# A change to a kernel

A Trainium2 kernel in raw Bass. Each change is traced through the code before it is run; then its result is given, and at the end why.

## The inputs

From the reference program:

~~~python
kernel_name = 'mk_early_fusion_d1_tok_img4096_r4_01d379'
~~~

The reference program's inputs, by name, type and shape:

~~~text
x: float32 [4, 128, 64, 2]
txt: float32 [4, 512, 1024]
L0_tok_log_dt: float32 [128]
L0_tok_B: float32 [128, 64, 2]
L0_tok_inv_A_real: float32 [128, 64]
L0_tok_A_imag: float32 [128, 64]
L0_attn_W_in: float32 [4096, 1024]
L0_attn_conv_w: float32 [2048, 4]
L0_attn_conv_b: float32 [2048]
L0_attn_Wx: float32 [96, 2048]
L0_attn_dt_ln_w: float32 [64]
L0_attn_b_ln_w: float32 [16]
L0_attn_c_ln_w: float32 [16]
L0_attn_Wdt: float32 [2048, 64]
L0_attn_dt_bias: float32 [2048]
L0_attn_A: float32 [2048, 16]
L0_attn_D_param: float32 [2048]
L0_attn_W_out: float32 [1024, 2048]
L0_ffn_A_w: float32 [512, 1024]
L0_ffn_B_w: float32 [1024, 512]
L0_ffn_Wq_w: float32 [16, 1024]
L0_ffn_keys: float32 [64, 16]
~~~

## The kernel

This version passes the check below. Parts that the changes do not touch are left out, as marked.

~~~python
import numpy as np
from contextlib import ExitStack
import concourse.bass as bass
from concourse import mybir
P = 128
F32 = mybir.dt.float32
F32R = mybir.dt.float32r
ALU = mybir.AluOpType
ACT = mybir.ActivationFunctionType
AX = mybir.AxisListType.X
B = 4
HS, NS = 128, 64
L = 1024
KC = L // P
TOK = 640
TT = TOK // P
HALF = TOK // 2
D = 2048
DC = D // P
N = 16
R = 64
RBC = R + 2 * N
TAPS = 4
E = 64
RANK = 8
RD = 16
BN = E * RANK
MC = BN // P
NA, NB1, NB2 = 16, 8, 8
NV = NA + NB1 + NB2
TWO_PI_HI = 6.28125
TWO_PI_MID = 0.0019350051879882812
TWO_PI_LO = 2 * np.pi - TWO_PI_HI - TWO_PI_MID
ROUND = 1.5 * 2.0 ** 23
PI_MAX = 3.1415925
LN_EPS = 1e-5
RMS_EPS = 1e-6
def tokens_part(nc, a, sem):
    with ExitStack() as ctx:
        sb = lambda name, shape: ctx.enter_context(nc.sbuf_tensor(name, shape, F32))
# ... lines 41 to 56 left out
        ps = [ctx.enter_context(nc.psum_tensor(f"t_ps{g}", [P, 8, 64], F32)) for g in range(8)]
# ... lines 58 to 67 left out
        def _(sp):
            n = 0
            for half in range(2):
                rows = slice(64 * half, 64 * half + 64)
                for dst, src in ((aim, a["aimT"]), (iar, a["iarT"]), (br, a["brT"]), (bi, a["biT"])):
                    sp.dma_start(dst[rows, :], src).then_inc(ld, 16)
                sp.dma_start(cr[rows, :, :], a["crT"]).then_inc(ld, 16)
                sp.dma_start(ci[rows, :, :], a["ciT"]).then_inc(ld, 16)
                n += 6
            sp.dma_start(ldt[:, :], a["log_dt"].partition_broadcast(P)).then_inc(ld, 16)
            sp.dma_start(cst[:, :], a["cst"]).then_inc(ld, 16)
            assert n + 2 == 14
            sp.wait_ge(ev, 8)
            for hh in range(2):
                for c in range(B):
                    p0 = 64 * hh + NA * c
                    dst = a["h_all"][c, 64 * hh:64 * hh + 64, :].rearrange("h (a b) -> a h b", a=NA)
                    sp.dma_start(dst, kout[p0:p0 + NA, :, :]).then_inc(st, 16)
            for c in range(B):
                sp.dma_start(a["h_all"][c, P:TOK, :], a["txt"][c]).then_inc(st, 16)
            sp.wait_ge(st, 16 * 12)
# ... lines 89 to 92 left out
        def _(act):
            act.wait_ge(ld, 16 * 14)
            act.activation(small["dt"][:], ldt[:], ACT.Exp).then_inc(ac, 1)
            act.activation(small["are"][:], iar[:], ACT.Exp).then_inc(ac, 1)
            act.wait_ge(dv, marks_mag)
            act.activation(mag[:], mag[:], ACT.Exp).then_inc(ac, 1)
            for x, (t, m) in enumerate(((own, marks_arg[0]), (swp, marks_arg[1]))):
                act.wait_ge(dv, m)
                act.activation(t[:], t[:], ACT.Sin).then_inc(ac, 1)
# ... lines 102 to 187 left out
        def _(pe):
            pe.wait_ge(dv, marks["w"])
            for g in range(8):
                for x in range(8):
                    for hh in range(2):
                        h = 64 * hh + 8 * g + x
                        last = pe.matmul(ps[g][64 * hh:64 * hh + 64, x, :], w[:, h, :], e2[:, h, :],
                                         start=True, stop=True)
                last.then_inc(mm, 1)
CREDIT = 4
DMA = 16
RING_A, RING_U, RING_C = 4, 2, 3
SHARE = 4
def done(count):
    return count + CREDIT
def stored(count):
    return DMA * count + DMA
def over_chunks(eng, body):
    with eng.Fori(0, DC // 2 - 1) as c2:
        for place in range(2):
            body(2 * c2 + place, place, c2, False)
    for place in range(2):
        body(DC - 2 + place, place, DC // 2 - 1, place == 1)
def newton_step(dve, v, r, t, eps, counter, at):
    dve.scalar_tensor_tensor(out=t, in0=v, scalar=eps, in1=r, op0=ALU.add, op1=ALU.mult).then_inc(counter, 1)
    dve.wait_ge(counter, done(at + 1))
    dve.tensor_tensor(t, t, r, ALU.mult).then_inc(counter, 1)
    dve.wait_ge(counter, done(at + 2))
    dve.tensor_scalar(t, t, -0.5, 1.5, ALU.mult, ALU.add).then_inc(counter, 1)
    dve.wait_ge(counter, done(at + 3))
    dve.tensor_tensor(r, r, t, ALU.mult).then_inc(counter, 1)
    dve.wait_ge(counter, done(at + 4))
def row(t, i):
    return t[bass.ds(i, 1)].squeeze(0)
def mixer_part(nc, a, sem):
    with ExitStack() as ctx:
        sb = lambda name, shape: ctx.enter_context(nc.sbuf_tensor(name, shape, F32))
        pair = lambda name: [sem(f"{name}{x}") for x in range(2)]
        b_bc, c_bc = sb("b_bc", [P, N, TOK]), sb("c_bc", [P, N, TOK])
        xnT = sb("xnT", [P, 2, KC, TOK])
        decay = sb("decay", [P, RING_A, TOK])
# ... lines 229 to 245 left out
        conv_b, dt_bias, d_par = (vec[:, DC * x:DC * x + DC] for x in range(3))
        ln_w = sb("ln_w", [P, RBC])
        ident = sb("ident_sb", [P, P])
        h_t = sb("h_t", [P, 2, L])
        stats = sb("stats", [P, 2, 2, 6])
        mv = sb("mv", [P, 4])
        ssm = sb("ssm", [P, TT, RBC])
        ssm_ms = sb("ssm_ms", [P, 3, TT])
        ssm_r = sb("ssm_r", [P, 3, TT])
        ssm_t = sb("ssm_t", [P, 3, TT])
        inv_count = sb("inv_count", [P, 3, TT])
        consts = sb("consts", [P, 3])
        zero = sb("zero", [1, P])
        bank_pair = lambda name: ctx.enter_context(nc.psum_tensor(name, [P, 2, 512], F32))
        y_ps, g0, state_ps = bank_pair("y_ps"), bank_pair("g0"), bank_pair("state_ps")
        state = state_ps[:].rearrange("p x t -> p (x t)")[:, 0:TOK]
        g1 = ctx.enter_context(nc.psum_tensor("g1", [P, 512], F32))
        ssm_ps = ctx.enter_context(nc.psum_tensor("ssm_ps", [P, 512], F32))
        cst_ld, ht_ld, bc_st = sem("cst_ld"), pair("ht_ld"), sem("bc_st")
        wu_ld, wg_ld, wdt_ld, uy_ld = pair("wu_ld"), pair("wg_ld"), pair("wdt_ld"), pair("uy_ld")
        bc_ld = [sem(f"bc_ld{g}") for g in range(4)]
        u_st, y_st = sem("u_st"), sem("y_st")
        names = ("setup ln_bn ln_stat ln_root ln_newton ln_xn ln_tr ln_cp u_mm u_raw u_tap u_conv u_sig u_act wx_mm "
                 "rms_dve rms_root ssm_tr ssm_cp dl_mm dl_act dl_add du_ok g_mm g_act g_sig "
                 "exp_ok drive_ok drive_own scan_ok prod_ok sum_ok y_half y_gate y_ok").split()
        counters = [sem(n) for n in names]
        (setup, ln_bn, ln_stat, ln_root, ln_newton, ln_xn, ln_tr, ln_cp, u_mm, u_raw, u_tap, u_conv, u_sig, u_act, wx_mm,
         rms_dve, rms_root, ssm_tr, ssm_cp, dl_mm, dl_act, dl_add, du_ok, g_mm, g_act, g_sig,
         exp_ok, drive_ok, drive_own, scan_ok, prod_ok, sum_ok, y_half, y_gate, y_ok) = counters
        with nc.Block() as credits:
            @credits.gpsimd
            def _(pool):
                for s in counters:
                    pool.sem_inc(s, CREDIT)
                for s in (u_st, y_st):
                    pool.sem_inc(s, DMA)
        block = ctx.enter_context(nc.Block())
        v2 = lambda t: t.rearrange("p (x t) -> p x t", x=2)
        hv = lambda t: t[:, :, 0:HALF]
        half = lambda x: slice(HALF * x, HALF * x + HALF)
        RMS_STEPS = 14
        first_banks = (g0, y_ps)
        def pool_drives(i, n):
            return (N - N // SHARE) * i + n + 1 - (n + 1) // SHARE
        def own_drives(i, n):
            return N // SHARE * i + (n + 1) // SHARE
        @block.sync
        def _(sp):
            for dst, src in ((w_x[:], a["w_x"]), (a_par[:], a["A"]), (conv_w[:], a["conv_w"]),
# ... lines 295 to 300 left out
            def load_wu(c, place, j):
                sp.wait_ge(u_mm, done(j - 1))
                sp.dma_start(w_u[:, place], row(a["w_u"], c)).then_inc(wu_ld[place], DMA)
            def load_slot(c, place, i):
                sp.wait_ge(dl_mm, done(i - 1))
                sp.dma_start(w_dt[:, place], row(a["w_dt"], c)).then_inc(wdt_ld[place], DMA)
                sp.wait_ge(g_mm, done(2 * i - 2))
                sp.dma_start(w_g[:, place], row(a["w_g"], c)).then_inc(wg_ld[place], DMA)
                sp.wait_ge(y_st, stored(i - 1))
                sp.dma_start(u_y[:, place], row(a["u_scr"], i)).then_inc(uy_ld[place], DMA)
            def store_u(j):
                sp.wait_ge(u_act, done(j + 1))
                sp.dma_start(row(a["u_scr"], j), u_new[:]).then_inc(u_st, DMA)
            def store_y(b, c, place, i):
                sp.wait_ge(y_ok, done(i + 1))
                dst = a["y_scr"][TT * b:TT * b + TT, :, bass.ds(c, 1), :].squeeze(2).rearrange("t p k -> p t k")
                sp.dma_start(dst, u_y[:, place].rearrange("p (t k) -> p t k", t=TT)).then_inc(y_st, DMA)
            def broadcast_bc(b):
                sp.wait_ge(ssm_cp, done(2 * (b + 1)))
                sp.dma_start(a["bc_scr"][b], ssmT[R:RBC, :]).then_inc(bc_st, DMA)
                sp.wait_ge(bc_st, DMA * (b + 1))
                for g in range(4):
                    lo, hi = 4 * g, 4 * g + 4
                    k = N * (DC * b - 1) + hi
                    if b:
                        sp.wait_ge(drive_ok, done(pool_drives(DC * b - 1, hi - 1)))
                        sp.wait_ge(prod_ok, done(k))
                    sp.dma_start(b_bc[:, lo:hi, :], a["bc_scr"][b, lo:hi, :].partition_broadcast(P)).then_inc(bc_ld[g], DMA)
                    sp.dma_start(c_bc[:, lo:hi, :],
                                 a["bc_scr"][b, N + lo:N + hi, :].partition_broadcast(P)).then_inc(bc_ld[g], DMA)
            load_wu(0, 0, 0)
            load_wu(1, 1, 1)
            with sp.Fori(0, DC // 2 - 1) as c2:
                for place in range(2):
                    c = 2 * c2 + place
                    load_wu(c + 2, place, c + 2)
                    store_u(c)
            for c in range(DC - 2, DC):
                store_u(c)
            sp.wait_ge(u_st, stored(DC))
            load_slot(0, 0, 0)
            load_wu(0, 0, DC)
            broadcast_bc(0)
            for b in range(B):
                ahead = b + 1 < B
                def slot(c, place, c2, last, b=b, ahead=ahead):
                    i = c + DC * b
                    if not last:
                        load_slot(c + 1, 1 - place, i + 1)
                        if ahead:
                            load_wu(c + 1, 1 - place, i + DC + 1)
                    if ahead:
                        store_u(i + DC)
                    if ahead and last:
                        sp.wait_ge(u_st, stored(DC * (b + 2)))
                        load_slot(0, 0, DC * (b + 1))
                        if b + 2 < B:
                            load_wu(0, 0, DC * (b + 2))
                        broadcast_bc(b + 1)
                    store_y(b, c, place, i)
                over_chunks(sp, slot)
            sp.wait_ge(y_st, stored(DC * B))
        @block.scalar
        def _(act):
            def load_h(b, t):
                act.wait_ge(ln_tr, done(TT * b + t - 1))
                act.dma_start(h_t[:, (TT * b + t) % 2], a["h_all"][b, P * t:P * t + P, :]).then_inc(ht_ld[(TT * b + t) % 2], DMA)
            def root(k):
                act.wait_ge(ln_stat, done(k + 1))
                act.activation(mv[:, 3:4], mv[:, 1:2], ACT.Ln, bias=consts[:, 0:1]).then_inc(ln_root, 1)
                act.wait_ge(ln_root, done(2 * k + 1))
                act.activation(mv[:, 2:3], mv[:, 3:4], ACT.Exp, scale=-0.5).then_inc(ln_root, 1)
            def layer_norm(b):
                load_h(b, 0)
                load_h(b, 1)
                root(TT * b)
                for t in range(TT):
                    k = TT * b + t
                    if t + 1 < TT:
                        root(k + 1)
                    act.wait_ge(ln_tr, done(k + 1))
                    act.copy(xnT[:, b % 2, :, P * t:P * t + P],
                             first_banks[k % 2][:].rearrange("p x (k t) -> p (x k) t", t=P)).then_inc(ln_cp, 1)
                    if t + 2 < TT:
                        load_h(b, t + 2)
            def u_out(c, j, bank):
                act.wait_ge(u_mm, done(j + 1))
                act.wait_ge(u_act, done(j))
                act.copy(v2(raw[:, TAPS - 1:]), hv(bank)).then_inc(u_raw, 1)
                act.wait_ge(wx_mm, done(j))
                act.wait_ge(u_st, stored(j))
                act.activation(v2(u_new[:]), hv(bank), ACT.Identity, bias=conv_b[:, bass.ds(c, 1)],
                               scale=conv_w[:, bass.ds(c * TAPS + TAPS - 1, 1)]).then_inc(u_tap, 1)
            def sigmoid(t, x, counter, at):
                act.activation(t, x, ACT.Exp, scale=-1.0).then_inc(counter, 1)
# ... lines 396 to 398 left out
                act.activation(t, t, ACT.Exp, scale=-1.0).then_inc(counter, 1)
            def u_sigmoid(j):
                act.wait_ge(u_conv, done(3 * j + 3))
                sigmoid(raw[:, TAPS - 1:], u_new[:], u_sig, 3 * j)
            def softplus(step, c, place, i, y_used):
                bias = dt_bias[:, bass.ds(c, 1)]
                if step == 0:
                    act.wait_ge(dl_mm, done(i + 1))
                    act.wait_ge(du_ok, done(i - 1))
                    act.wait_ge(dl_add, done(i))
                    act.wait_ge(y_ok, done(y_used))
                    act.activation(v2(delta[:, place]), hv(g0), ACT.Relu, bias=bias).then_inc(dl_act, 1)
                    act.activation(v2(sp_tmp[:]), hv(g0), ACT.Abs, bias=bias).then_inc(dl_act, 1)
                elif step == 1:
                    act.wait_ge(dl_act, done(4 * i + 2))
                    act.activation(sp_tmp[:], sp_tmp[:], ACT.Exp, scale=-1.0).then_inc(dl_act, 1)
                else:
                    act.wait_ge(dl_act, done(4 * i + 3))
                    act.activation(sp_tmp[:], sp_tmp[:], ACT.Ln, bias=consts[:, 2:3]).then_inc(dl_act, 1)
            def gate(x, i):
                act.wait_ge(g_mm, done(2 * i + x + 1))
                act.wait_ge(y_gate, done(i))
                act.copy(s_gate[:, half(x)], g1[:, 0:HALF]).then_inc(g_act, 1)
            def gate_sigmoid(i, steps):
                act.wait_ge(g_act, done(2 * i + 2))
# ... lines 424 to 430 left out
            def ssm_out(b):
                act.wait_ge(ssm_tr, done(b + 1))
                act.copy(ssmT[:, 0:4 * P], g0[0:RBC, 0, :]).then_inc(ssm_cp, 1)
                act.copy(ssmT[:, 4 * P:], g0[0:RBC, 1, 0:P]).then_inc(ssm_cp, 1)
            act.preload_act_table_set("natural_log_exp_and_others")
            act.wait_ge(setup, done(7))
            act.wait_ge(cst_ld, DMA * 10)
            layer_norm(0)
            with act.Fori(0, DC // 2) as c2:
                for place in range(2):
                    c = 2 * c2 + place
                    u_out(c, c, first_banks[place])
                    u_sigmoid(c)
            ssm_root(0)
            ssm_out(0)
            for b in range(B):
                ahead = b + 1 < B
                for step in range(3):
                    softplus(step, 0, 0, DC * b, DC * b)
                if ahead:
                    layer_norm(b + 1)
                def slot(c, place, c2, last, b=b, ahead=ahead):
                    i = c + DC * b
                    finish = ahead and last
                    for n in range(N):
                        k = N * i + n
                        if n == 0:
                            act.wait_ge(dl_add, done(i + 1))
                        act.wait_ge(scan_ok, done(k - RING_A + 1))
                        act.activation(decay[:, n % RING_A], delta[:, place], ACT.Exp,
                                       scale=a_par[:, bass.ds(c * N + n, 1)]).then_inc(exp_ok, 1)
                        if n == (6 if finish else 8) and ahead:
                            u_out(c, i + DC, g0)
                        if n == (9 if finish else 13):
                            gate(0, i)
                        if 12 <= n < 15 and not last:
                            softplus(n - 12, c + 1, 1 - place, i + 1, i)
                        if n == (11 if finish else 15) and ahead:
                            u_sigmoid(i + DC)
                        if n == 15 and finish:
                            ssm_root(b + 1)
                    gate(1, i)
                    gate_sigmoid(i, i + 1 if last else i + 2)
                    if finish:
                        ssm_out(b + 1)
                over_chunks(act, slot)
        @block.gpsimd
        def _(pool):
            def silu(j):
                pool.wait_ge(u_sig, done(3 * j + 3))
                pool.tensor_tensor(u_new[:], u_new[:], raw[:, TAPS - 1:], ALU.mult).then_inc(u_act, 1)
            with pool.Fori(0, DC) as c:
                silu(c)
            for b in range(B):
                ahead = b + 1 < B
                def slot(c, place, c2, last, b=b, ahead=ahead):
                    i = c + DC * b
                    finish = ahead and last
                    for n in range(N):
                        k = N * i + n
                        if n == 0:
                            pool.wait_ge(du_ok, done(i + 1))
                        if n % 4 == 0:
                            pool.wait_ge(bc_ld[n // 4], 2 * DMA * (b + 1))
                        if n == 12 and finish:
                            silu(i + DC)
                        if n % SHARE == SHARE - 1:
                            continue
                        pool.wait_ge(scan_ok, done(k - RING_U + 1))
                        pool.tensor_tensor(drive[:, n % RING_U], du[:, place], b_bc[:, n], ALU.mult).then_inc(drive_ok, 1)
                    if ahead and not last:
                        silu(i + DC)
                over_chunks(pool, slot)
        @block.vector
        def _(dve):
            def moments(k):
                dve.wait_ge(ht_ld[k % 2], DMA * (k // 2 + 1))
                for x in range(2):
                    dve.bn_stats(stats[:, k % 2, x], h_t[:, k % 2, 512 * x:512 * x + 512]).then_inc(ln_bn, 1)
            def gather(k):
                dve.wait_ge(ln_bn, done(2 * k + 2))
                dve.wait_ge(ln_xn, done(k))
                dve.bn_aggr(mv[:, 0:2], stats[:, k % 2].rearrange("p x s -> p (x s)")).then_inc(ln_stat, 1)
            def layer_norm(b):
                moments(TT * b)
                gather(TT * b)
                for k in range(TT * b, TT * b + TT):
                    more = k + 1 < TT * b + TT
                    if more:
                        moments(k + 1)
                    dve.wait_ge(ln_root, done(2 * k + 2))
                    newton_step(dve, mv[:, 1:2], mv[:, 2:3], mv[:, 3:4], LN_EPS, ln_newton, 4 * k)
                    dve.tensor_scalar(h_t[:, k % 2], h_t[:, k % 2], mv[:, 0:1], mv[:, 2:3],
                                      ALU.subtract, ALU.mult).then_inc(ln_xn, 1)
                    if more:
                        gather(k + 1)
            def conv(s, c, j):
                if s == 0:
                    dve.wait_ge(u_raw, done(j + 1))
                    dve.wait_ge(u_tap, done(j + 1))
                else:
                    dve.wait_ge(u_conv, done(3 * j + s))
                lo = TAPS - 2 - s
                dve.scalar_tensor_tensor(out=u_new[:], in0=raw[:, lo:lo + TOK],
                                         scalar=conv_w[:, bass.ds(c * TAPS + TAPS - 2 - s, 1)], in1=u_new[:],
                                         op0=ALU.mult, op1=ALU.add).then_inc(u_conv, 1)
            def step_size(place, i, uses):
                dve.wait_ge(dl_act, done(4 * i + 4))
                dve.tensor_tensor(delta[:, place], delta[:, place], sp_tmp[:], ALU.add).then_inc(dl_add, 1)
                dve.wait_ge(dl_add, done(i + 1))
                dve.wait_ge(uy_ld[place], DMA * uses)
                dve.tensor_tensor(du[:, place], delta[:, place], u_y[:, place], ALU.mult).then_inc(du_ok, 1)
            parts = ((0, R), (R, R + N), (R + N, RBC))
            def ssm_squares(b):
                at = RMS_STEPS * b
                dve.wait_ge(wx_mm, done(DC * (b + 1)))
                dve.tensor_copy(ssm[:].rearrange("p t r -> p (t r)"), ssm_ps[:, 0:TT * RBC]).then_inc(rms_dve, 1)
                dve.wait_ge(rms_dve, done(at + 1))
                dve.wait_ge(ln_tr, done(TT * (b + 1)))
                sq = h_t[:, 0, 0:TT * RBC].rearrange("p (t r) -> p t r", r=RBC)
                dve.tensor_tensor(sq, ssm[:], ssm[:], ALU.mult).then_inc(rms_dve, 1)
                dve.wait_ge(rms_dve, done(at + 2))
                for x, (lo, hi) in enumerate(parts):
                    dve.tensor_reduce(ssm_ms[:, x], sq[:, :, lo:hi], AX, ALU.add).then_inc(rms_dve, 1)
                dve.wait_ge(rms_dve, done(at + 5))
                dve.tensor_tensor(ssm_ms[:], ssm_ms[:], inv_count[:], ALU.mult).then_inc(rms_dve, 1)
            def ssm_scale(b):
# ... lines 558 to 564 left out
                dve.tensor_tensor(ssm[:], ssm[:], ln_w[:].unsqueeze(1).broadcast_to([P, TT, RBC]), ALU.mult).then_inc(rms_dve, 1)
            dve.memset(consts[:, 0:1], LN_EPS).then_inc(setup, 1)
            dve.memset(consts[:, 1:2], RMS_EPS).then_inc(setup, 1)
            dve.memset(consts[:, 2:3], 1.0).then_inc(setup, 1)
            dve.memset(inv_count[:, 0], 1.0 / R).then_inc(setup, 1)
            dve.memset(inv_count[:, 1:3], 1.0 / N).then_inc(setup, 1)
            dve.memset(zero[:], 0.0).then_inc(setup, 1)
            dve.memset(raw[:, 0:TAPS - 1], 0.0).then_inc(setup, 1)
            dve.wait_ge(cst_ld, DMA * 10)
            dve.wait_ge(setup, done(7))
            layer_norm(0)
            with dve.Fori(0, DC // 2) as c2:
                for place in range(2):
                    for s in range(TAPS - 1):
                        conv(s, 2 * c2 + place, 2 * c2 + place)
            ssm_squares(0)
            ssm_scale(0)
            for b in range(B):
                ahead = b + 1 < B
                step_size(0, DC * b, DC // 2 * b + 1)
                if ahead:
                    layer_norm(b + 1)
                def slot(c, place, c2, last, b=b, ahead=ahead):
                    i = c + DC * b
                    finish = ahead and last
                    def product(n):
                        k = N * i + n
                        dve.wait_ge(scan_ok, done(k + 1))
                        dve.wait_ge(sum_ok, done(k - RING_C + 1))
                        dve.tensor_tensor(prod[:, n % RING_C], state, c_bc[:, n], ALU.mult).then_inc(prod_ok, 1)
                    for n in range(N):
                        k = N * i + n
                        s0 = n - (6 if finish else 9)
                        if 0 <= s0 < 3 and ahead:
                            conv(s0, c, i + DC)
                        if n == 13 and finish:
                            ssm_squares(b + 1)
                        if n == 15 and finish:
                            ssm_scale(b + 1)
                        if n == 15 and not last:
                            step_size(1 - place, i + 1, c2 + (DC // 2 * b + 1 + place))
                        if n % 4 == 0:
                            dve.wait_ge(bc_ld[n // 4], 2 * DMA * (b + 1))
                        own = n % SHARE == SHARE - 1
                        if own:
                            dve.tensor_tensor(drive[:, n % RING_U], du[:, place], b_bc[:, n], ALU.mult).then_inc(drive_own, 1)
                        if n:
                            product(n - 1)
                        if own:
                            dve.wait_ge(drive_own, done(own_drives(i, n)))
                        else:
                            dve.wait_ge(drive_ok, done(pool_drives(i, n)))
                        dve.wait_ge(exp_ok, done(k + 1))
                        dve.wait_ge(prod_ok, done(k))
                        dve.tensor_tensor_scan(state, decay[:, n % RING_A], drive[:, n % RING_U], 0.0,
                                               ALU.mult, ALU.add).then_inc(scan_ok, 1)
                    product(N - 1)
                    dve.wait_ge(sum_ok, done(N * i + N))
                    dve.scalar_tensor_tensor(out=v2(u_y[:, place]), in0=v2(u_y[:, place]), scalar=d_par[:, bass.ds(c, 1)],
                                             in1=hv(y_ps), op0=ALU.mult, op1=ALU.add).then_inc(y_half, 1)
                    dve.wait_ge(y_half, done(i + 1))
                    dve.wait_ge(g_act, done(2 * i + 2))
                    dve.tensor_tensor(u_y[:, place], u_y[:, place], s_gate[:], ALU.mult).then_inc(y_gate, 1)
                    dve.wait_ge(y_gate, done(i + 1))
                    dve.wait_ge(g_sig, done(3 * i + 3))
                    dve.tensor_tensor(u_y[:, place], u_y[:, place], sp_tmp[:], ALU.mult).then_inc(y_ok, 1)
                over_chunks(dve, slot)
        @block.tensor
        def _(pe):
            def layer_norm(b):
                for t in range(TT):
                    k = TT * b + t
                    bank = first_banks[k % 2]
                    pe.wait_ge(ln_xn, done(k + 1))
                    pe.wait_ge(ln_cp, done(k - 1))
                    if t == 0 and b:
                        pe.wait_ge(dl_act, done(4 * DC * (b - 1) + 4))
                        pe.wait_ge(y_half, done(DC * (b - 1)))
                    for m in range(KC):
                        last = pe.transpose(bank[:, m // 4, P * (m % 4):P * (m % 4) + P], h_t[:, k % 2, P * m:P * m + P], ident[:])
                    last.then_inc(ln_tr, 1)
            def u_step(m, place, bank, xn):
                for x in range(2):
                    last = pe.matmul(bank[:, x, 0:HALF], w_u[:, place, m, :], xnT[:, xn, m, half(x)],
                                     start=(m == 0), stop=(m == KC - 1))
                if m == KC - 1:
                    last.then_inc(u_mm, 1)
            def u_first(place, c, uses):
                pe.wait_ge(wu_ld[place], DMA * uses)
                pe.wait_ge(u_tap, done(c - 1))
                for m in range(KC):
                    u_step(m, place, first_banks[place], 0)
            def gate_step(s, place, xn):
# ... lines 658 to 661 left out
                if m == KC - 1:
                    last.then_inc(g_mm, 1)
            def clear_ssm():
                pe.matmul(ssm_ps[:, 0:TT * RBC], zero[:], w_x[0:1, 0:TT * RBC], start=True, stop=False, skip_group_check=True)
            def wx(c, j):
                pe.wait_ge(u_act, done(j + 1))
                for t in range(TT):
                    last = pe.matmul(ssm_ps[:, RBC * t:RBC * t + RBC], u_new[:, P * t:P * t + P], w_x[:, bass.ds(c * RBC, RBC)],
                                     start=False, stop=False, skip_group_check=True)
                last.then_inc(wx_mm, 1)
            def ssm_transpose(b):
                pe.wait_ge(rms_dve, done(RMS_STEPS * (b + 1)))
                pe.wait_ge(u_tap, done(DC * (b + 1)))
                for t in range(TT):
                    last = pe.transpose(g0[0:RBC, t // 4, P * (t % 4):P * (t % 4) + P], ssm[:, t, :], ident[:])
                last.then_inc(ssm_tr, 1)
            def step_product(place, i, uses):
                pe.wait_ge(wdt_ld[place], DMA * uses)
                for x in range(2):
                    last = pe.matmul(g0[:, x, 0:HALF], w_dt[:, place, :], ssmT[0:R, half(x)], start=True, stop=True)
                last.then_inc(dl_mm, 1)
            pe.wait_ge(cst_ld, DMA * 10)
            pe.wait_ge(setup, done(7))
            layer_norm(0)
            clear_ssm()
            pe.wait_ge(ln_cp, done(TT))
            u_first(0, 0, 1)
            with pe.Fori(0, DC // 2 - 1) as c2:
                for place in range(2):
                    u_first(1 - place, 2 * c2 + place + 1, c2 + 1 + place)
                    wx(2 * c2 + place, 2 * c2 + place)
            u_first(1, DC - 1, DC // 2)
            wx(DC - 2, DC - 2)
            wx(DC - 1, DC - 1)
            ssm_transpose(0)
            for b in range(B):
                ahead = b + 1 < B
                pe.wait_ge(ssm_cp, done(2 * (b + 1)))
                step_product(0, DC * b, DC // 2 * b + 1)
                if ahead:
                    layer_norm(b + 1)
                    pe.wait_ge(rms_dve, done(RMS_STEPS * b + 1))
                    clear_ssm()
                    pe.wait_ge(ln_cp, done(TT * (b + 2)))
                def slot(c, place, c2, last, b=b, ahead=ahead):
                    i = c + DC * b
                    j = i + DC
                    finish = ahead and last
                    for n in range(N):
                        k = N * i + n
                        if n == 0 and ahead:
                            pe.wait_ge(wu_ld[place], DMA * (c2 + (DC // 2 * (b + 1) + 1)))
                            pe.wait_ge(dl_act, done(4 * i + 4))
                        if ahead:
                            for m in ((2 * n, 2 * n + 1) if finish else range(3) if n == 0 else (n + 2,)):
# ... lines 717 to 719 left out
                        if g == 0:
                            pe.wait_ge(wg_ld[place], DMA * (c2 + (DC // 2 * b + 1)))
                            pe.wait_ge(g_act, done(2 * i))
                        if g == KC // 2:
# ... lines 724 to 746 left out
def output_part(nc, a, sem):
    TILES = B * TT
    with ExitStack() as ctx:
        sb = lambda name, shape: ctx.enter_context(nc.sbuf_tensor(name, shape, F32))
        pair = lambda name: [sem(f"{name}{x}") for x in range(2)]
        split = lambda name, shape: [ctx.enter_context(nc.sbuf_tensor(f"{name}_{x}", shape, F32R)) for x in ("hi", "lo")]
# ... lines 753 to 755 left out
        ident = sb("o_ident", [P, P])
# ... lines 757 to 760 left out
        xnT = sb("o_xnT", [P, KC, P])
        stage = (h[:, 0], h[:, 1], xn[:], xnT[:].rearrange("p k t -> p (k t)"))
# ... lines 763 to 766 left out
        carrier = sb("carrier", [P, 5])
        scal = sb("scal", [P, 4])
        stats, mv, eps = sb("o_stats", [P, 2, 6]), sb("o_mv", [P, 4]), sb("o_eps", [P, 1])
        psum = lambda name, shape: ctx.enter_context(nc.psum_tensor(name, shape, F32))
# ... lines 771 to 776 left out
        counters = [sem(n) for n in names]
# ... lines 778 to 781 left out
            def _(pool):
                for s in counters:
                    pool.sem_inc(s, CREDIT)
                for s in out_st:
                    pool.sem_inc(s, DMA)
        block = ctx.enter_context(nc.Block())
        SEL = 9
        def over_tiles(eng, body):
            with eng.Fori(0, TILES // 2 - 1) as q2:
                for place in range(2):
# ... lines 792 to 795 left out
        def _(sp):
            def load(q):
                sp.wait_ge(y_lo_ok, done(q))
                sp.dma_start(y_raw[:], row(a["y_scr"], q)).then_inc(y_ld, DMA)
            def load_h(q, place, uses):
                sp.wait_ge(out_st[place], stored(uses))
                sp.dma_start(h[:, place], row(a["h_rows"], q)).then_inc(h_ld[place], DMA)
            load(0)
            sp.dma_start(ident[:], a["ident"]).then_inc(ld, DMA)
            for c in range(DC):
                sp.wait_ge(w_lo_ok, done(c - len(stage) + 1))
                sp.dma_start(stage[c % len(stage)], a["w_out"][:, c, :]).then_inc(stage_ld[c % len(stage)], DMA)
            for dst, src in ((w_q[:], a["w_q"]), (w_a[:], a["w_a"]), (keys[:], a["keysT"]), (w_b[:], a["w_b"])):
                sp.dma_start(dst, src).then_inc(ld, DMA)
            sp.wait_ge(w_lo_ok, done(DC))
            load_h(0, 0, 0)
            def tile(q, place, q2, last):
                if not last:
                    load(q + 1)
                    load_h(q + 1, 1 - place, q2 if place == 0 else q2 + 1)
                sp.wait_ge(out_ok, done(q + 1))
                sp.dma_start(row(a["out"], q), h[:, place]).then_inc(out_st[place], DMA)
            over_tiles(sp, tile)
            for s in out_st:
                sp.wait_ge(s, stored(TILES // 2))
        @block.tensor
        def _(pe):
# ... lines 823 to 870 left out
        def _(act):
            def root(q):
                act.wait_ge(o_stat, done(q + 1))
                act.activation(mv[:, 2:3], mv[:, 1:2], ACT.Ln, bias=eps[:]).then_inc(o_root, 1)
                act.wait_ge(o_root, done(2 * q + 1))
                act.activation(mv[:, 3:4], mv[:, 2:3], ACT.Exp, scale=-0.5).then_inc(o_root, 1)
            act.preload_act_table_set("natural_log_exp_and_others")
            act.wait_ge(o_setup, done(1))
            def split_y(q):
                act.wait_ge(y_ld, DMA * (q + 1))
                act.wait_ge(o_mm, done(q))
                act.copy(y_hi[:], y_raw[:]).then_inc(y_hi_ok, 1)
            split_y(0)
            for c in range(DC):
                act.wait_ge(stage_ld[c % len(stage)], DMA * (c // len(stage) + 1))
                act.copy(w_hi[:, c], stage[c % len(stage)]).then_inc(w_hi_ok, 1)
            root(0)
            def tile(q, place, q2, last):
                if not last:
                    split_y(q + 1)
                act.wait_ge(xt_mm, done(q + 1))
                act.wait_ge(z_mm, done(q))
                act.copy(xnT[:].rearrange("p k t -> p (k t)"), t_ps[:]).then_inc(xt_cp, 1)
                act.wait_ge(q_mm, done(q + 1))
                act.copy(qT[:], s_ps[0:RD, 0:P]).then_inc(q_cp, 1)
                act.wait_ge(sel, done(SEL * q + 3))
                act.activation(ex[:], score[:], ACT.Exp, bias=scal[:, 0:1]).then_inc(sel_exp, 1)
                act.wait_ge(zt_mm, done(q + 1))
                act.wait_ge(f_mm, done(q))
                act.copy(zgT[:].rearrange("p m t -> p (m t)"), t_ps[:, 0:BN]).then_inc(zt_cp, 1)
                if not last:
                    root(q + 1)
            over_tiles(act, tile)
# ... lines 904 to 965 left out
def build(nc, a):
    with ExitStack() as ctx:
        sem = lambda name: ctx.enter_context(nc.semaphore(name))
# ... lines 969 to 1006 left out
def kernel(**inputs):
    import concourse.bacc as bacc
    from concourse.bass_utils import run_bass_kernel_spmd
    nc = bacc.Bacc("TRN2", target_bir_lowering=False, num_devices=1)
    arrays = layouts({k: np.asarray(v) for k, v in inputs.items()})
    a = {k: nc.dram_tensor(f"in_{k}", v.shape, F32, kind="ExternalInput").ap() for k, v in arrays.items()}
    for name, shape in (("h_all", [B, TOK, L]), ("u_scr", [B * DC, P, TOK]), ("y_scr", [B * TT, P, DC, P]),
                        ("bc_scr", [B, 2 * N, TOK])):
        a[name] = nc.dram_tensor(name, shape, F32, kind="Internal").ap()
    out = nc.dram_tensor("out", [B, TOK, L], F32, kind="ExternalOutput").ap()
    tiles = lambda t: t.rearrange("b (t p) l -> (b t) p l", p=P)
    a["h_rows"], a["out"] = tiles(a["h_all"]), tiles(out)
    build(nc, a)
    r = run_bass_kernel_spmd(nc, [{f"in_{k}": v for k, v in arrays.items()}], core_ids=[0])
    return r.results[0]["out"]
~~~

## The check

Each version is built for the chip and then run in the instruction-level simulator with its race detector on. The run must end, and the outputs must be finite and agree with the reference within bounds. A version can fail by a data race, a semaphore race, a deadlock, NaN or inf, wrong values, a read of memory that it has not written, or a refusal by the build. The simulator fills memory that was never written with NaN and refuses most reads of bytes that still belong to an earlier tile. The race detector takes semaphore waits and drains, with what follows from them, as order. Queue order serves between TensorE's matmuls and transposes, except in the row-tile case below; on another engine it does not order a compute instruction's write after an earlier compute instruction's read, whatever the distance. It also counts as data races, when nothing orders them, two engines on one PSUM bank and 32-partition quadrant, reads included; two matmuls from different row tiles of one tiling mode into one bank and quadrant; and two Pool instructions in which different Q7 cores both read or both write the same 16 partitions, the cores being counted from each operand's start partition. A wait on an engine's compute instruction covers its earlier compute instructions. Most reads of SBUF or PSUM bytes last written under another tensor's name are refused, padding included.

## Change 1, to the kernel above

~~~diff
--- before.py
+++ after.py
@@ -249,6 +249,7 @@
         h_t = sb("h_t", [P, 2, L])
         stats = sb("stats", [P, 2, 2, 6])
         mv = sb("mv", [P, 4])
+        carrier = sb("ln_carrier", [P, 1])
         ssm = sb("ssm", [P, TT, RBC])
         ssm_ms = sb("ssm_ms", [P, 3, TT])
         ssm_r = sb("ssm_r", [P, 3, TT])
@@ -261,23 +262,27 @@
         state = state_ps[:].rearrange("p x t -> p (x t)")[:, 0:TOK]
         g1 = ctx.enter_context(nc.psum_tensor("g1", [P, 512], F32))
         ssm_ps = ctx.enter_context(nc.psum_tensor("ssm_ps", [P, 512], F32))
+        h_first = b_bc[:].rearrange("p n t -> p (n t)")
+        xn_out = decay[:].rearrange("p a t -> p (a t)")
         cst_ld, ht_ld, bc_st = sem("cst_ld"), pair("ht_ld"), sem("bc_st")
+        h0_ld = [sem(f"h0_ld{t}") for t in range(TT)]
+        xn_st, xn_ld = pair("xn_st"), sem("xn_ld")
         wu_ld, wg_ld, wdt_ld, uy_ld = pair("wu_ld"), pair("wg_ld"), pair("wdt_ld"), pair("uy_ld")
         bc_ld = [sem(f"bc_ld{g}") for g in range(4)]
         u_st, y_st = sem("u_st"), sem("y_st")
         names = ("setup ln_bn ln_stat ln_root ln_newton ln_xn ln_tr ln_cp u_mm u_raw u_tap u_conv u_sig u_act wx_mm "
                  "rms_dve rms_root ssm_tr ssm_cp dl_mm dl_act dl_add du_ok g_mm g_act g_sig "
-                 "exp_ok drive_ok drive_own scan_ok prod_ok sum_ok y_half y_gate y_ok").split()
+                 "exp_ok drive_ok drive_own scan_ok prod_ok sum_ok y_half y_gate y_ok ln_carried").split()
         counters = [sem(n) for n in names]
         (setup, ln_bn, ln_stat, ln_root, ln_newton, ln_xn, ln_tr, ln_cp, u_mm, u_raw, u_tap, u_conv, u_sig, u_act, wx_mm,
          rms_dve, rms_root, ssm_tr, ssm_cp, dl_mm, dl_act, dl_add, du_ok, g_mm, g_act, g_sig,
-         exp_ok, drive_ok, drive_own, scan_ok, prod_ok, sum_ok, y_half, y_gate, y_ok) = counters
+         exp_ok, drive_ok, drive_own, scan_ok, prod_ok, sum_ok, y_half, y_gate, y_ok, ln_carried) = counters
         with nc.Block() as credits:
             @credits.gpsimd
             def _(pool):
                 for s in counters:
                     pool.sem_inc(s, CREDIT)
-                for s in (u_st, y_st):
+                for s in (u_st, y_st, *xn_st):
                     pool.sem_inc(s, DMA)
         block = ctx.enter_context(nc.Block())
         v2 = lambda t: t.rearrange("p (x t) -> p x t", x=2)
@@ -285,6 +290,14 @@
         half = lambda x: slice(HALF * x, HALF * x + HALF)
         RMS_STEPS = 14
         first_banks = (g0, y_ps)
+        def h_at(k, place):
+            return h_first[:, L * k:L * k + L] if place is None else h_t[:, place]
+        def over_first(eng, body):
+            with eng.Fori(0, DC // 2 - 2) as c2:
+                for place in range(2):
+                    body(2 * c2 + place, place, c2, True)
+            for c in range(DC - 4, DC):
+                body(c, c % 2, c // 2, c + TT < B * TT)
         def pool_drives(i, n):
             return (N - N // SHARE) * i + n + 1 - (n + 1) // SHARE
         def own_drives(i, n):
@@ -328,6 +341,11 @@
                     sp.dma_start(b_bc[:, lo:hi, :], a["bc_scr"][b, lo:hi, :].partition_broadcast(P)).then_inc(bc_ld[g], DMA)
                     sp.dma_start(c_bc[:, lo:hi, :],
                                  a["bc_scr"][b, N + lo:N + hi, :].partition_broadcast(P)).then_inc(bc_ld[g], DMA)
+            def load_xn(b):
+                for t in range(TT):
+                    sp.dma_start(xnT[:, b % 2, :, P * t:P * t + P], a["xn_scr"][TT * b + t]).then_inc(xn_ld, DMA)
+            for t in range(TT):
+                sp.dma_start(h_at(t, None), row(a["h_rows"], t)).then_inc(h0_ld[t], DMA)
             load_wu(0, 0, 0)
             load_wu(1, 1, 1)
             with sp.Fori(0, DC // 2 - 1) as c2:
@@ -340,6 +358,9 @@
             sp.wait_ge(u_st, stored(DC))
             load_slot(0, 0, 0)
             load_wu(0, 0, DC)
+            sp.wait_ge(xn_st[0], stored((B * TT - TT) // 2))
+            sp.wait_ge(xn_st[1], stored((B * TT - TT + 1) // 2))
+            load_xn(1)
             broadcast_bc(0)
             for b in range(B):
                 ahead = b + 1 < B
@@ -356,33 +377,28 @@
                         load_slot(0, 0, DC * (b + 1))
                         if b + 2 < B:
                             load_wu(0, 0, DC * (b + 2))
+                            sp.wait_ge(g_mm, done(2 * DC * (b + 1)))
+                            load_xn(b + 2)
                         broadcast_bc(b + 1)
                     store_y(b, c, place, i)
                 over_chunks(sp, slot)
             sp.wait_ge(y_st, stored(DC * B))
         @block.scalar
         def _(act):
-            def load_h(b, t):
-                act.wait_ge(ln_tr, done(TT * b + t - 1))
-                act.dma_start(h_t[:, (TT * b + t) % 2], a["h_all"][b, P * t:P * t + P, :]).then_inc(ht_ld[(TT * b + t) % 2], DMA)
+            def load_h(k, place):
+                act.dma_start(h_t[:, place], row(a["h_rows"], k)).then_inc(ht_ld[place], DMA)
             def root(k):
                 act.wait_ge(ln_stat, done(k + 1))
                 act.activation(mv[:, 3:4], mv[:, 1:2], ACT.Ln, bias=consts[:, 0:1]).then_inc(ln_root, 1)
                 act.wait_ge(ln_root, done(2 * k + 1))
                 act.activation(mv[:, 2:3], mv[:, 3:4], ACT.Exp, scale=-0.5).then_inc(ln_root, 1)
-            def layer_norm(b):
-                load_h(b, 0)
-                load_h(b, 1)
-                root(TT * b)
-                for t in range(TT):
-                    k = TT * b + t
-                    if t + 1 < TT:
-                        root(k + 1)
-                    act.wait_ge(ln_tr, done(k + 1))
-                    act.copy(xnT[:, b % 2, :, P * t:P * t + P],
-                             first_banks[k % 2][:].rearrange("p x (k t) -> p (x k) t", t=P)).then_inc(ln_cp, 1)
-                    if t + 2 < TT:
-                        load_h(b, t + 2)
+            def norm_out(k, place, uses):
+                act.wait_ge(ln_tr, done(k + 1))
+                act.wait_ge(xn_st[place], stored(uses))
+                act.copy(xn_out[:, L * place:L * place + L].rearrange("p (x k) -> p x k", x=2), state_ps[:]).then_inc(ln_cp, 1)
+                act.wait_ge(ln_cp, done(k + 1))
+                act.dma_start(row(a["xn_scr"], k), xn_out[:, L * place:L * place + L].rearrange("p (k t) -> p k t", t=P)
+                              ).then_inc(xn_st[place], DMA)
             def u_out(c, j, bank):
                 act.wait_ge(u_mm, done(j + 1))
                 act.wait_ge(u_act, done(j))
@@ -435,20 +451,34 @@
             act.preload_act_table_set("natural_log_exp_and_others")
             act.wait_ge(setup, done(7))
             act.wait_ge(cst_ld, DMA * 10)
-            layer_norm(0)
-            with act.Fori(0, DC // 2) as c2:
-                for place in range(2):
-                    c = 2 * c2 + place
-                    u_out(c, c, first_banks[place])
-                    u_sigmoid(c)
+            load_h(TT, TT % 2)
+            load_h(TT + 1, (TT + 1) % 2)
+            root(0)
+            for t in range(TT):
+                if t + 1 < TT:
+                    root(t + 1)
+                act.wait_ge(ln_tr, done(t + 1))
+                act.copy(xnT[:, 0, :, P * t:P * t + P],
+                         first_banks[t % 2][:].rearrange("p x (k t) -> p (x k) t", t=P)).then_inc(ln_cp, 1)
+            def first(c, place, c2, norm):
+                k = c + TT
+                u_out(c, c, first_banks[place])
+                if norm:
+                    root(k)
+                u_sigmoid(c)
+                if norm:
+                    norm_out(k, 1 - place, c2)
+                    if not isinstance(c, int) or k + 2 < B * TT:
+                        load_h(k + 2, 1 - place)
+            over_first(act, first)
+            for s in range(2):
+                act.wait_ge(xn_st[s], stored((B * TT - TT + s) // 2))
             ssm_root(0)
             ssm_out(0)
             for b in range(B):
                 ahead = b + 1 < B
                 for step in range(3):
                     softplus(step, 0, 0, DC * b, DC * b)
-                if ahead:
-                    layer_norm(b + 1)
                 def slot(c, place, c2, last, b=b, ahead=ahead):
                     i = c + DC * b
                     finish = ahead and last
@@ -503,27 +533,19 @@
                 over_chunks(pool, slot)
         @block.vector
         def _(dve):
-            def moments(k):
-                dve.wait_ge(ht_ld[k % 2], DMA * (k // 2 + 1))
+            def moments(k, place):
                 for x in range(2):
-                    dve.bn_stats(stats[:, k % 2, x], h_t[:, k % 2, 512 * x:512 * x + 512]).then_inc(ln_bn, 1)
-            def gather(k):
+                    dve.bn_stats(stats[:, 0 if place is None else place, x],
+                                 h_at(k, place)[:, 512 * x:512 * x + 512]).then_inc(ln_bn, 1)
                 dve.wait_ge(ln_bn, done(2 * k + 2))
                 dve.wait_ge(ln_xn, done(k))
-                dve.bn_aggr(mv[:, 0:2], stats[:, k % 2].rearrange("p x s -> p (x s)")).then_inc(ln_stat, 1)
-            def layer_norm(b):
-                moments(TT * b)
-                gather(TT * b)
-                for k in range(TT * b, TT * b + TT):
-                    more = k + 1 < TT * b + TT
-                    if more:
-                        moments(k + 1)
-                    dve.wait_ge(ln_root, done(2 * k + 2))
-                    newton_step(dve, mv[:, 1:2], mv[:, 2:3], mv[:, 3:4], LN_EPS, ln_newton, 4 * k)
-                    dve.tensor_scalar(h_t[:, k % 2], h_t[:, k % 2], mv[:, 0:1], mv[:, 2:3],
-                                      ALU.subtract, ALU.mult).then_inc(ln_xn, 1)
-                    if more:
-                        gather(k + 1)
+                dve.tensor_copy(carrier[:], stats[:, 0, 0, 0:1]).then_inc(ln_carried, 1)
+                dve.bn_aggr(mv[:, 0:2], stats[:, 0 if place is None else place].rearrange("p x s -> p (x s)")).then_inc(ln_stat, 1)
+            def normalize(k, place):
+                dve.wait_ge(ln_root, done(2 * k + 2))
+                newton_step(dve, mv[:, 1:2], mv[:, 2:3], mv[:, 3:4], LN_EPS, ln_newton, 4 * k)
+                dve.tensor_scalar(h_at(k, place), h_at(k, place), mv[:, 0:1], mv[:, 2:3],
+                                  ALU.subtract, ALU.mult).then_inc(ln_xn, 1)
             def conv(s, c, j):
                 if s == 0:
                     dve.wait_ge(u_raw, done(j + 1))
@@ -546,7 +568,7 @@
                 dve.wait_ge(wx_mm, done(DC * (b + 1)))
                 dve.tensor_copy(ssm[:].rearrange("p t r -> p (t r)"), ssm_ps[:, 0:TT * RBC]).then_inc(rms_dve, 1)
                 dve.wait_ge(rms_dve, done(at + 1))
-                dve.wait_ge(ln_tr, done(TT * (b + 1)))
+                dve.wait_ge(ln_tr, done(TT * B))
                 sq = h_t[:, 0, 0:TT * RBC].rearrange("p (t r) -> p t r", r=RBC)
                 dve.tensor_tensor(sq, ssm[:], ssm[:], ALU.mult).then_inc(rms_dve, 1)
                 dve.wait_ge(rms_dve, done(at + 2))
@@ -572,18 +594,25 @@
             dve.memset(raw[:, 0:TAPS - 1], 0.0).then_inc(setup, 1)
             dve.wait_ge(cst_ld, DMA * 10)
             dve.wait_ge(setup, done(7))
-            layer_norm(0)
-            with dve.Fori(0, DC // 2) as c2:
-                for place in range(2):
-                    for s in range(TAPS - 1):
-                        conv(s, 2 * c2 + place, 2 * c2 + place)
+            for t in range(TT):
+                dve.wait_ge(h0_ld[t], DMA)
+                moments(t, None)
+                normalize(t, None)
+            def first(c, place, c2, norm):
+                k = c + TT
+                if norm:
+                    dve.wait_ge(ht_ld[1 - place], DMA * (c2 + 1))
+                    moments(k, 1 - place)
+                for s in range(TAPS - 1):
+                    conv(s, c, c)
+                if norm:
+                    normalize(k, 1 - place)
+            over_first(dve, first)
             ssm_squares(0)
             ssm_scale(0)
             for b in range(B):
                 ahead = b + 1 < B
                 step_size(0, DC * b, DC // 2 * b + 1)
-                if ahead:
-                    layer_norm(b + 1)
                 def slot(c, place, c2, last, b=b, ahead=ahead):
                     i = c + DC * b
                     finish = ahead and last
@@ -631,18 +660,11 @@
                 over_chunks(dve, slot)
         @block.tensor
         def _(pe):
-            def layer_norm(b):
-                for t in range(TT):
-                    k = TT * b + t
-                    bank = first_banks[k % 2]
-                    pe.wait_ge(ln_xn, done(k + 1))
-                    pe.wait_ge(ln_cp, done(k - 1))
-                    if t == 0 and b:
-                        pe.wait_ge(dl_act, done(4 * DC * (b - 1) + 4))
-                        pe.wait_ge(y_half, done(DC * (b - 1)))
-                    for m in range(KC):
-                        last = pe.transpose(bank[:, m // 4, P * (m % 4):P * (m % 4) + P], h_t[:, k % 2, P * m:P * m + P], ident[:])
-                    last.then_inc(ln_tr, 1)
+            def norm_transpose(k, place, bank):
+                pe.wait_ge(ln_xn, done(k + 1))
+                for m in range(KC):
+                    last = pe.transpose(bank[:, m // 4, P * (m % 4):P * (m % 4) + P], h_at(k, place)[:, P * m:P * m + P], ident[:])
+                last.then_inc(ln_tr, 1)
             def u_step(m, place, bank, xn):
                 for x in range(2):
                     last = pe.matmul(bank[:, x, 0:HALF], w_u[:, place, m, :], xnT[:, xn, m, half(x)],
@@ -682,27 +704,29 @@
                 last.then_inc(dl_mm, 1)
             pe.wait_ge(cst_ld, DMA * 10)
             pe.wait_ge(setup, done(7))
-            layer_norm(0)
+            for t in range(TT):
+                pe.wait_ge(ln_cp, done(t - 1))
+                norm_transpose(t, None, first_banks[t % 2])
             clear_ssm()
             pe.wait_ge(ln_cp, done(TT))
             u_first(0, 0, 1)
-            with pe.Fori(0, DC // 2 - 1) as c2:
-                for place in range(2):
-                    u_first(1 - place, 2 * c2 + place + 1, c2 + 1 + place)
-                    wx(2 * c2 + place, 2 * c2 + place)
-            u_first(1, DC - 1, DC // 2)
-            wx(DC - 2, DC - 2)
-            wx(DC - 1, DC - 1)
+            def first(c, place, c2, norm):
+                if not isinstance(c, int) or c + 1 < DC:
+                    u_first(1 - place, c + 1, c2 + 1 + place)
+                wx(c, c)
+                if norm:
+                    pe.wait_ge(ln_cp, done(c + TT))
+                    norm_transpose(c + TT, 1 - place, state_ps)
+            over_first(pe, first)
             ssm_transpose(0)
             for b in range(B):
                 ahead = b + 1 < B
                 pe.wait_ge(ssm_cp, done(2 * (b + 1)))
                 step_product(0, DC * b, DC // 2 * b + 1)
                 if ahead:
-                    layer_norm(b + 1)
                     pe.wait_ge(rms_dve, done(RMS_STEPS * b + 1))
                     clear_ssm()
-                    pe.wait_ge(ln_cp, done(TT * (b + 2)))
+                    pe.wait_ge(xn_ld, TT * DMA * (b + 1))
                 def slot(c, place, c2, last, b=b, ahead=ahead):
                     i = c + DC * b
                     j = i + DC
@@ -805,13 +829,16 @@
             for c in range(DC):
                 sp.wait_ge(w_lo_ok, done(c - len(stage) + 1))
                 sp.dma_start(stage[c % len(stage)], a["w_out"][:, c, :]).then_inc(stage_ld[c % len(stage)], DMA)
+            sp.wait_ge(w_lo_ok, done(DC - len(stage) + 1))
+            load_h(0, 0, 0)
             for dst, src in ((w_q[:], a["w_q"]), (w_a[:], a["w_a"]), (keys[:], a["keysT"]), (w_b[:], a["w_b"])):
                 sp.dma_start(dst, src).then_inc(ld, DMA)
+            load(1)
             sp.wait_ge(w_lo_ok, done(DC))
-            load_h(0, 0, 0)
             def tile(q, place, q2, last):
                 if not last:
-                    load(q + 1)
+                    if not isinstance(q, int):
+                        load(q + 2)
                     load_h(q + 1, 1 - place, q2 if place == 0 else q2 + 1)
                 sp.wait_ge(out_ok, done(q + 1))
                 sp.dma_start(row(a["out"], q), h[:, place]).then_inc(out_st[place], DMA)
@@ -1011,7 +1038,7 @@
     arrays = layouts({k: np.asarray(v) for k, v in inputs.items()})
     a = {k: nc.dram_tensor(f"in_{k}", v.shape, F32, kind="ExternalInput").ap() for k, v in arrays.items()}
     for name, shape in (("h_all", [B, TOK, L]), ("u_scr", [B * DC, P, TOK]), ("y_scr", [B * TT, P, DC, P]),
-                        ("bc_scr", [B, 2 * N, TOK])):
+                        ("bc_scr", [B, 2 * N, TOK]), ("xn_scr", [B * TT, P, KC, P])):
         a[name] = nc.dram_tensor(name, shape, F32, kind="Internal").ap()
     out = nc.dram_tensor("out", [B, TOK, L], F32, kind="ExternalOutput").ap()
     tiles = lambda t: t.rearrange("b (t p) l -> (b t) p l", p=P)
~~~

### Trace

1. The hunks, in order.
- `carrier` [P,1] is added in SBUF. `h_first` is a view of `b_bc` and `xn_out` a view of `decay`. New semaphores: `h0_ld` x5, `xn_st` x2, `xn_ld`, `ln_carried`.
- Credits now cover `ln_carried` (4) and `xn_st` (16 each). `h_at` and `over_first` are new.
- SP loads five h tiles into `b_bc`, reloads batches 1 to 3 from `xn_scr` through `load_xn`, and gains waits on `xn_st` and `g_mm`.
- ACT loses `layer_norm` and gains `norm_out` through `state_ps`, `decay` and `xn_scr`.
- DVE gets `moments`/`normalize`, the carrier copy, and `ln_tr` at `TT * B` in `ssm_squares`.
- PE gets `norm_transpose` and loses the `dl_act`/`y_half` waits. It now waits on `xn_ld`.
- In the output part, `load_h(0)` moves earlier and `load` runs one tile further ahead. DRAM gains `xn_scr`.

2. Sizes. `h_first` is 16*640 = 10240 elements per partition and five tiles need 5120. `xn_out` is 4*640 = 2560 and two places need 2048. The `state_ps` read is [P,2,512] and the output `"p (x k) -> p x k"` is [P,2,512]. Transpose m lands at flat column 128m, so the `"p (k t)"` store matches `xn_scr[k]` as [P,8,128], and `load_xn` writes [P,8,128]. SBUF growth is one element per partition. Nine semaphores are added; the total cannot be formed from the printed lines.

3. `over_first` trips. The Fori gives c2 0..5, so c = 0..11. Python then gives c = 12..15 with c2 = 6,6,7,7. `norm` is true for c <= 14, so k = 5..19. c = 15 gives 20 < 20, false. All fifteen remaining tiles are covered.

4. Do the `h_t` loads match their waits? `load_h(5, 1)` and `load_h(6, 0)` come first. At c=0 DVE waits `ht_ld[1]` >= 16, and at c=1 `ht_ld[0]` >= 16. After k=5, ACT loads k=7 into place 1, and c=2 waits for 32. At c=12 k+2 = 19 is loaded; at c=13 it is 20 and is skipped. c=14 waits `ht_ld[1]` >= 16*8, and place 1 got k = 5,7,...,19, eight loads. Each reload follows `act.wait_ge(ln_tr, done(k + 1))`, hence the PE reads, the DVE normalize and DVE's own `ht_ld` wait. Neither a data nor a semaphore race remains.

5. `xn_out` reuse and `xn_st`. c=0 uses place 1 with `stored(0)` = 16, the credit. c=2 waits for 32, one store landed. c=14 waits `stored(7)`. Even c gives 8 stores on `xn_st[1]` and odd c gives 7 on `xn_st[0]`. The final waits are `stored(15 // 2)` and `stored(16 // 2)`, that is 7 and 8, on ACT and on SP alike. ACT therefore writes `decay` for the scan only after the stores have read it. The store itself waits `ln_cp` at done(k+1), so it sees the copy. SP's DRAM read follows full increments, as the Trainium skill's DMA page requires.

6. `state_ps`. PE waits `pe.wait_ge(ln_cp, done(c + TT))`. At c=0 that is five copies, at c=7 twelve (tiles 0..11, before k=12 is written), at c=14 nineteen. So the ACT read of k-1 is over before PE writes k, and ACT reads after `ln_tr`. The Trainium skill's PSUM page makes overlap on a bank and quadrant a collision; none occurs here. The first scan waits `exp_ok`, which ACT raises after all its copies.

7. Are DVE's statistics safe with `stats[:, 0]` reused for all of t = 0..4? `bn_aggr` at t reads it and `bn_stats` at t+1 writes it, and DVE queue order does not serve. Between them stands `dve.wait_ge(ln_root, done(2 * k + 2))`, and ACT's root waited `ln_stat`, which `bn_aggr` raised. That closes it, and it covers the earlier carrier copy as well, for both its write of `carrier` and its read of `stats`. In-place normalize follows `ln_bn` at done(2k+2). The `mv` overwrite waits `ln_xn` at done(k). For k=5, `stats[:, 1]` is freshly written, while the carrier reads `stats[:, 0]`, written at t=4. The dynamic wait on `ht_ld` stands directly before `bn_stats` with no carrier. Nothing printed gives a rule against it, and the Trainium skill does not say; this remains an uncertainty about the build.

8. Can the first phase deadlock? Take c=0. PE does `u_first(1 - place, 1, 1)` after `u_tap` at done(0) and `wu_ld[1]`. ACT does `u_out(0)` and then root(5), which needs DVE moments(5); DVE runs those before its convs. Convs need `u_raw`/`u_tap`, already given. `u_sigmoid(0)` needs the convs. Pool silu follows, then PE `wx(0)`. DVE normalize(5) needs root(5), issued before `u_sigmoid`. PE transposes 5 and ACT `norm_out` proceeds. No wait points backwards. At c=13 PE runs `u_first(0, 14, 8)`, and place 0 has had loads 0,2,...,14, eight. At c=14 it runs `u_first(1, 15, 8)`, also the eighth. c=15 skips it.

9. `b_bc` reuse. Each initial tile waits its own `h0_ld[t]`, so DVE reads landed bytes, and PE follows `ln_xn`. `broadcast_bc(0)` waits `ssm_cp`, which follows `ssm_tr`, a PE event after every transpose; DVE's writes preceded those. The name is `b_bc` throughout, so no read crosses tensor names.

10. `load_xn`. `load_xn(1)` fills the untouched `xnT[:, 1]`. PE at b=0 waits 5*16 = 80, all five landed. In b=0's last slot SP waits `g_mm` at done(32), every gate group of batch 0, and then overwrites `xnT[:, 0]`. The u matmuls of batch 1 use the other half. Batch 3 repeats this at b=1 after done(64), and PE's waits are 160 and 240. PE has passed wait 80 before `g_mm` can reach 32, so later loads do not supply it.

11. Does that `g_mm` wait stall the last slot? Part of the PE slot and `gate_step` is left out. The printed inputs of chunk 15's gates are `wg_ld` (loaded one slot earlier) and `g_act` at done(2i), which rests on `y_gate` of an earlier chunk. The instructions SP holds back are `load_xn(b + 2)` and `broadcast_bc(b + 1)`, both needed next batch, and `store_y` of this chunk. `load_slot(0, ...)` for the next batch waits only for the store of chunk 14, issued in the previous slot. No cycle is visible.

12. Waits removed with `layer_norm(b + 1)`. They guarded `g0` and `y_ps` for transposes that no longer use them. `g0` for u steps still has `pe.wait_ge(dl_act, done(4 * i + 4))`, and `step_product(0)` follows `ssm_cp`. For `y_ps` at b=0, `ssm_transpose` waits `u_tap` at done(16), after the last ACT read. On DVE, `step_size(0)` writes `du` and its own drive reads it at n=3. Pool waited `du_ok` and DVE waited `drive_ok` at n=0, so the write is covered. `ssm_squares` writes `h_t[:, 0]` after `ln_tr` at done(20), when all loads and transposes are over. `ssm` is rewritten after `wx_mm`, a later PE event than the earlier transpose.

13. Output part. `load_h(0, 0, 0)` writes `h[:, 0]`, which is stage 0, last used by chunk 12. `done(DC - len(stage) + 1)` = done(13) covers chunk 12's low split; the low part is formed from the high one, though its DVE lines are left out. Stage 1 is reloaded with h only after `done(DC)`. `load(1)` waits `y_lo_ok` at done(1), the split of tile 0. For q = 0..17 `load(q + 2)` brings tiles 2..19, and the two static tiles bring none, if `over_tiles`, partly left out, has the shape of `over_chunks`.

14. Could `load(q + 2)` before `load_h(q + 1)` deadlock? It needs `y_lo(q + 1)`. ACT's `split_y(q + 1)` opens tile q and waits `o_mm` at done(q+1), the projection of tile q. The projection of tile q+1 needs the y split before h(q+1) can be added, so the split does not naturally depend on h(q+1). The DVE lines are left out; no cycle appears in what is printed. ACT passed its `y_ld` wait before `y_lo_ok` rises, so the single `y_ld` has one load in flight.

15. Weighing. Every printed new access has an ordering line. The riskiest is `decay` serving as `xn_out`, closed by ACT's final `xn_st` waits at 7 and 8 stores. Left uncertain are the builder's handling of dynamic waits before `bn_stats` and the unseen DVE order in the output part. The forecast is a pass.

Verdict before the run: it passes the check (chance of passing: 82 in 100).

### Result

The version passed the check.

## Why change 1 passed

A near version deadlocked:

~~~text
DeadlockException: Deadlock detected!
simulate(): machine quiescent with 29 timeline(s) still parked — deadlock:
  core 0 I-1131: parked on SemWait { wait: SyncWait { sync_type: semaphore, id: 138, ant_name: Some("ln_tr"), wait_mode: sem_ge_imm, wait_value: Some(8), wait_reg: None }, receive_overhead_ns: 4 }
  core 0 I-11920: parked on SemWait { wait: SyncWait { sync_type: semaphore, id: 140, ant_name: Some("u_mm"), wait_mode: sem_ge_reg, wait_value: None, wait_reg: Some("SP_tmp_465") }, receive_overhead_ns: 0 }
[cut]
~~~

From that version to this one:

~~~diff
--- before.py
+++ after.py
@@ -387,5 +387,4 @@
         def _(act):
             def load_h(k, place):
-                act.wait_ge(ln_tr, done(k - 1))
                 act.dma_start(h_t[:, place], row(a["h_rows"], k)).then_inc(ht_ld[place], DMA)
             def root(k):
~~~

The easiest place to break is ACT's prologue. It issues `load_h(TT, TT % 2)` and `load_h(TT + 1, (TT + 1) % 2)` before `root(0)`.

In the near version `load_h` began with `act.wait_ge(ln_tr, done(k - 1))`. For k = 5 that is done(4) = 8, the parked value on `ln_tr`. I-1131 is likely this wait.

That count needs four transposed tiles, and each transposition waits `ln_xn`. DVE's `normalize` waits `ln_root` for that, and only ACT's `root` raises it, later in ACT's own queue. This is a cycle. SP's park on `u_mm` is likely downstream, since the u matmuls follow the first five tiles.

The passing version needs no wait there. Tiles 0 to 4 live in `h_first`, the view of `b_bc`, so both places of `h_t` are unused when tiles 5 and 6 are loaded. Later loads of k+2 come after `norm_out`, whose `act.wait_ge(ln_tr, done(k + 1))` is exactly the removed count for tile k+2. Reuse therefore stays ordered.

The deciding rule comes from the code and the message: an engine's queue does not pass a wait whose increments depend on its own later instructions. The version was not run on a chip.

The trace in hindsight. The forecast was right. Step 4 gives the key half: each reload follows `act.wait_ge(ln_tr, done(k + 1))`. It does not say why the first two loads need no wait, and step 8 starts its deadlock search at c=0, past the prologue where the near version stuck.

Step 11 is false in "waits only for the store of chunk 14": `load_slot` at i = 16 also waits `dl_mm` at done(15) and `g_mm` at done(30).

The pass settles, for the build and the simulator, step 7's doubt about the wait before `bn_stats` and the doubts in steps 11, 13 and 14, which rested on left-out PE, DVE and `over_tiles` lines.

To carry over. When a prefetch is hoisted ahead of the stage that starts a pipeline, recount its reuse wait for the first calls. If the buffer is still unused, that wait may ask for work that the same engine issues only later.
